# A change to a kernel

A Trainium2 kernel in raw Bass. Each change is traced through the code before it is run; then its result is given, and at the end why.

## The inputs

From the reference program:

~~~python
kernel_name = 'mk_decoder_preln_d1_seqx_r4_5d173c'
~~~

The reference program's inputs, by name, type and shape:

~~~text
x: float32 [8, 512, 256]
ctx_1024: float32 [8, 64, 256]
L0_attn_Wqa: float32 [256, 64]
L0_attn_Wqb: float32 [64, 256]
L0_attn_Wkva: float32 [256, 32]
L0_attn_Wkvb: float32 [32, 128]
L0_attn_Wout: float32 [256, 256]
L0_attn_bout: float32 [256]
L0_xattn_wq: float32 [256, 1024]
L0_xattn_wk: float32 [256, 1024]
L0_xattn_wv: float32 [256, 1024]
L0_xattn_wo: float32 [1024, 256]
L0_xattn_bo: float32 [256]
L0_xattn_w1: float32 [256, 1024]
L0_xattn_b1: float32 [1024]
L0_xattn_w2: float32 [1024, 256]
L0_xattn_b2: float32 [256]
L0_xattn_ln1_g: float32 [256]
L0_xattn_ln1_b: float32 [256]
L0_xattn_ln2_g: float32 [256]
L0_xattn_ln2_b: float32 [256]
L0_ffn_W1: float32 [1024, 256]
L0_ffn_b1: float32 [1024]
L0_ffn_W2: float32 [256, 1024]
L0_ffn_b2: float32 [256]
~~~

## The kernel

This version passes the check below. Parts that the changes do not touch are left out, as marked.

~~~python
from contextlib import ExitStack
import numpy as np
import concourse.bass as bass
from concourse import mybir
F32 = mybir.dt.float32
F32R = mybir.dt.float32r
BF16 = mybir.dt.bfloat16
ALU = mybir.AluOpType
ACT = mybir.ActivationFunctionType
AX_X = mybir.AxisListType.X
P = 128
B = 8
S = 512
TT = S // P
E = 256
C = E // P
H = 16
KVH = 4
G = H // KVH
D = E // H
QL = 64
KVL = 32
R = QL + KVL
# ... lines 24 to 27 left out
CTX = 64
FT = 1024 // P
EPS = 1e-5
ROPE_BASE = 10000.0
# ... lines 32 to 37 stand in the diff
def rope_tables():
    inv = (1.0 / ROPE_BASE ** (np.arange(0, D, 2, dtype=np.float32) / np.float32(D))).astype(np.float32)
    angle = np.outer(inv, np.arange(S, dtype=np.float32)).astype(np.float32)
    cos = np.repeat(np.cos(angle), 2, axis=0)
    sin = np.repeat(np.sin(angle), 2, axis=0)
# ... lines 43 to 58 left out
def project_phase(nc, a, scr):
    with ExitStack() as ctx:
        def sb(name, shape, dt):
            return ctx.enter_context(nc.sbuf_tensor("p1_" + name, shape, dt))
        def ps(name, shape):
            return ctx.enter_context(nc.psum_tensor("p1_" + name, shape, F32))
# ... lines 65 to 71 stand in the diff
        wq = sb("wq", [R, E], F32)
        wq_swap = sb("wq_swap", [R, E], F32)
        wkv = sb("wkv", [R, KVH, D, 2], F32)
        wk = sb("wk", [R, KW], F32)
        wk_swap = sb("wk_swap", [R, KW], F32)
        wv = sb("wv", [R, KW], F32)
        cos = sb("cos", [P, S], F32)
        sin = sb("sin", [P, S], F32)
        eps = sb("eps", [P, TT], F32)
        minus_half = sb("minus_half", [P, TT], F32)
        x = sb("x", [P, 2, TT, E], F32)
        stats = sb("stats", [P, 2, TT, 6], F32)
        mv = sb("mv", [P, 2, TT, 2], F32)
        var = sb("var", [P, 2, TT], F32)
        rstd = sb("rstd", [P, 2, TT], F32)
# ... lines 87 to 92 stand in the diff
        rem = sb("rem", [P, RING, S], F32)
        part = [sb(f"part{i}", [P, RING, S], BF16) for i in range(3)]
        v = sb("v", [P, 2, KVH, TT, 2 * D], F32)
        psT = [ps(f"psT{c}", [P, S]) for c in range(C)]
        psL = ps("psL", [P, S])
        psX = [ps(f"psX{i}", [P, S]) for i in range(2)]
        psR = [ps(f"psR{i}", [P, S]) for i in range(2)]
        psV = ps("psV", [P, TT, KVH, D])
        zeroed = sem("zeroed")
# ... lines 102 to 108 stand in the diff
        rstd_ready = sem("rstd_ready")
        xn_ready = sem("xn_ready")
        T_ready = sem("T_ready")
# ... lines 112 to 117 stand in the diff
        rot_ready = sem("rot_ready")
        hi_ready = sem("hi_ready")
        rem_ready = sem("rem_ready")
        mid_ready = sem("mid_ready")
        parts_ready = sem("parts_ready")
        parts_out = [sem(f"parts_out{i}") for i in range(RING)]
        V_ready = sem("V_ready")
        V_free = sem("V_free")
# ... lines 126 to 129 left out
        def _(sp):
            sp.wait_ge(zeroed, 2)
            sp.sem_inc(zeroed, -2)
            for dst, src in ((wa[:, :, 0:QL], a["L0_attn_Wqa"].rearrange("(c p) r -> p c r", p=P)),
                             (wa[:, :, QL:R], a["L0_attn_Wkva"].rearrange("(c p) r -> p c r", p=P)),
                             (wq[0:QL, :], a["L0_attn_Wqb"]),
# ... lines 136 to 173 stand in the diff
            nc.vector.memset(wkv[:, :, :, :], 0.0).then_inc(zeroed, 1)
            nc.vector.memset(v[:, :, :, :, :], 1.0)
            nc.vector.memset(eps[:, :], EPS)
            nc.vector.memset(minus_half[:, :], -0.5)
# ... lines 178 to 182 left out
            for g in range(KVH):
                cols = slice(g * D, (g + 1) * D)
                src = wkv[:, g, :, 0].rearrange("r (n two) -> r n two", two=2)
                dst = wk_swap[:, cols].rearrange("r (n two) -> r n two", two=2)
                nc.vector.tensor_copy(dst[:, :, 0], src[:, :, 1])
# ... lines 188 to 279 stand in the diff
                            act.sem_inc(V_ready, -1)
                            act.wait_ge(v_out[k], 16)
                            act.sem_inc(v_out[k], -16)
# ... lines 283 to 344 stand in the diff
            return ctx.enter_context(nc.sbuf_tensor("p2_" + name, shape, dt))
        def ps(name, shape):
            return ctx.enter_context(nc.psum_tensor("p2_" + name, shape, F32))
        def sem(name):
            return ctx.enter_context(nc.semaphore("p2_" + name))
        ident = sb("ident", [P, P], F32)
        ident_b = sb("ident_b", [P, P], BF16)
        mask = sb("mask", [P, 2, P], F32)
        mask_b = sb("mask_b", [P, 2, P], BF16)
        qs = sb("qs", [P, 2, H, S], BF16)
        ks = sb("ks", [P, 2, KVH, S], BF16)
# ... lines 356 to 359 left out
        widths = [S - P * j for j in range(TT)]
        starts = [G * sum(widths[:j]) for j in range(TT)]
        probs = sb("probs", [P, 2, G * sum(widths)], F32)
        o = sb("o", [P, 2, S], F32)
        stage = [sb(f"stage{i}", [P, SPLIT], F32) for i in range(2)]
# ... lines 365 to 369 left out
        stack_in = [[sem(f"stack_in{k}_{g}") for g in range(KVH)] for k in range(2)]
# ... lines 371 to 373 left out
        dve_step = sem("dve_step")
        m_ready = sem("m_ready")
# ... lines 376 to 388 stand in the diff
        block = ctx.enter_context(nc.Block())
        @block.sync
        def _(sp):
# ... lines 392 to 403 stand in the diff
                sp.sem_inc(m_ready, -1)
                for i in range(MROWS):
                    row = SROWS + i
                    sp.dma_start(qs[row:row + 1, k].rearrange("o h (t q) -> o (h t) q", t=TT), mparts[i][:, :]
                                 ).then_inc(m_in[k], 16)
            def store(b, g):
                sp.wait_ge(o_ready, 1)
                sp.sem_inc(o_ready, -1)
                for r in range(G):
# ... lines 413 to 419 stand in the diff
                        load(b + 2, k, g)
            for k in range(2):
                for g in range(KVH):
                    load(k, k, g)
# ... lines 424 to 429 left out
            for i in range(2):
                sp.wait_ge(o_out[i], 16 * G)
        @block.vector
        def _(dve):
# ... lines 434 to 437 left out
            nc.vector.tensor_copy(mask_b[:, :, :], mask[:, :, :]).then_inc(consts_pe, 1)
            def maxima(g):
                for i, rp in AUNITS:
                    buf = (i * 2 + rp) % 2
                    h = g * G + 2 * rp
                    dve.wait_ge(A_ready, 1)
                    dve.sem_inc(A_ready, -1)
                    nc.vector.tensor_reduce(mx[:, h:h + 2, i], psA[buf][:, :, 0:P * (i + 1)], AX_X,
                                            ALU.max).then_inc(A_free, 1)
            def parts():
# ... lines 448 to 450 left out
                nc.vector.tensor_copy(mparts[0][:, :], mT).then_inc(dve_step, 1)
                dve.wait_ge(dve_step, 1)
                dve.sem_inc(dve_step, -1)
                nc.vector.tensor_tensor(mrem[:, :], mT, mparts[0][:, :], ALU.subtract).then_inc(dve_step, 1)
                nc.vector.engine_nop().then_inc(A_free, 2)
                dve.wait_ge(dve_step, 1)
                dve.sem_inc(dve_step, -1)
                nc.vector.tensor_copy(mparts[1][:, :], mrem[:, :]).then_inc(dve_step, 1)
                dve.wait_ge(dve_step, 1)
                dve.sem_inc(dve_step, -1)
                nc.vector.tensor_tensor(mparts[2][:, :], mrem[:, :], mparts[1][:, :], ALU.subtract).then_inc(m_ready, 1)
            def batch():
                for g in range(KVH):
                    maxima(g)
                parts()
            batch()
            with dve.Fori(0, B - 1):
# ... lines 468 to 474 stand in the diff
                act.sem_inc(o_out[i], 16 * G)
            def out(g):
                act.wait_ge(O_ready, 1)
                act.sem_inc(O_ready, -1)
                act.wait_ge(o_out[g % 2], 16 * G)
                act.sem_inc(o_out[g % 2], -(16 * G))
                nc.scalar.activation(o[:, g % 2, :], psO[g % 2][:, :], ACT.Copy).then_inc(o_ready, 1)
            with act.Fori(0, B):
                for g in range(KVH):
                    for s, (j, r0, n) in enumerate(SUNITS):
                        w = widths[j]
                        at = starts[j] + r0 * w
                        act.wait_ge(S_ready, 1)
# ... lines 488 to 493 stand in the diff
        @block.tensor
        def _(pe):
# ... lines 496 to 498 left out
            def score_rows(k, g, i, rp):
                buf = (i * 2 + rp) % 2
                pe.wait_ge(A_free, 1)
                pe.sem_inc(A_free, -1)
                n = P * (i + 1)
                for z in range(2):
                    h = g * G + 2 * rp + z
                    nc.tensor.matmul(psA[buf][:, z, 0:n], qs[0:SROWS, k, h, i * P:(i + 1) * P], ks[0:SROWS, k, g, 0:n],
                                     start=True, stop=False)
                    last = nc.tensor.matmul(psA[buf][:, z, n - P:n], ident_b[:, :], mask_b[:, 0, :], start=False, stop=True)
                last.then_inc(A_ready, 1)
            def maxima():
                pe.wait_ge(A_free, 2)
                pe.sem_inc(A_free, -2)
                nc.tensor.transpose(psA[0][0:H * TT, 0, 0:P], mx[:, :, :].rearrange("p h t -> p (h t)"),
                                    ident[:, :]).then_inc(mT_ready, 1)
            def score_cols(k, g, s):
                j, r0, n = SUNITS[s]
                w = widths[j]
                bank = psS[(g * 11 + s) % 2]
# ... lines 519 to 529 stand in the diff
                    last = nc.tensor.matmul(psO[g % 2][32 * r:32 * r + 32, j * P:S], v[:, k, g, j, :],
                                            probs[:, g % 2, at:at + w], start=(j == 0), stop=(j == TT - 1))
                if j == TT - 1:
                    last.then_inc(O_ready, 1)
            def batch(k, has_next):
# ... lines 535 to 539 left out
                        used[0] = n
                pe.wait_ge(m_in[k], 16 * MROWS)
# ... lines 542 to 556 stand in the diff
                                values(k, g - 1, j)
                        if s == 6:
                            exps(first + LAST[0] + 1)
                            values(k, g, 0)
# ... lines 561 to 568 stand in the diff
            for g in range(KVH):
                pe.wait_ge(stack_in[0][g], 16 * NIN)
                pe.sem_inc(stack_in[0][g], -(16 * NIN))
                for i, rp in AUNITS:
# ... lines 573 to 579 left out
def prepare_phase(nc, a, scr, w, cw):
    with ExitStack() as ctx:
        def sb(name, shape, dt):
            return ctx.enter_context(nc.sbuf_tensor("p3_" + name, shape, dt))
        def ps(name, shape):
            return ctx.enter_context(nc.psum_tensor("p3_" + name, shape, F32))
        def sem(name):
            return ctx.enter_context(nc.semaphore("p3_" + name))
        BT = P // CTX
        NTILE = B // BT
        WN = 2048
        ident = sb("ident", [P, P], F32)
        ones = sb("ones", [P, P], F32)
        stage = [sb(f"stage{i}", [P, WN], F32) for i in range(2)]
# ... lines 594 to 599 left out
        eps = sb("eps", [P, 1], F32)
        mhalf = sb("mhalf", [P, XH], F32)
        cx = sb("cx", [P, E], F32)
        stats = sb("stats", [P, 6], F32)
        mv = sb("mv", [P, 2], F32)
        var = sb("var", [P, 1], F32)
        rstd = sb("rstd", [P, 1], F32)
# ... lines 607 to 622 left out
        psV = [ps(f"psV{i}", [P, S]) for i in range(2)]
# ... lines 624 to 629 left out
        stage_in = [sem(f"stage_in{i}") for i in range(2)]
        staged = sem("staged")
        sum_pe = sem("sum_pe")
        total = sem("total")
        step = sem("step")
# ... lines 635 to 647 left out
        pool_step = sem("pool_step")
        cn_ready = sem("cn_ready")
        T_ready = sem("T_ready")
# ... lines 651 to 667 left out
        def _(sp):
            tiles = a["ctx_1024"].rearrange("(t b) s f -> t (b s) f", b=BT)
            def load(t):
                sp.dma_start(cx[:, :], tiles[t]).then_inc(cx_in, 16)
            def store(t):
                for z in range(BT):
                    sp.wait_ge(n_ready, 1)
                    sp.sem_inc(n_ready, -1)
                    for part, src in enumerate((nh, nl)):
                        sp.dma_start(scr["n"][BT * t + z, part], src[:, z].rearrange("p t n -> p (t n)").bitcast(F32)).then_inc(n_out, 16)
            load(0)
            sp.dma_start(ident[:, :], a["ident"]).then_inc(const_in, 16)
            for name, at, n in w["vectors"]:
                sp.dma_start(vecs[at:at + n, :], a[name].rearrange("(c p) -> c p", p=P)).then_inc(small_in, 16)
# ... lines 682 to 684 left out
            for i, (src, cc, _) in enumerate(terns):
                sp.dma_start(stage[i][:, :].rearrange("p (c n) -> p c n", c=cc), src).then_inc(stage_in[i], 16)
            sp.dma_start(sums[:, :], scr["o"][:, :, D, :].rearrange("b h t -> (b h) t")).then_inc(sums_in, 16)
# ... lines 688 to 693 left out
            sp.dma_start(scr["rden"].rearrange("b h t -> (b h) t"), sums[:, :]).then_inc(rden_out, 16)
# ... lines 695 to 706 left out
        def _(pool):
            def of_rows():
                pool.wait_ge(var_ready, 1)
                pool.sem_inc(var_ready, -1)
                nc.gpsimd.tensor_tensor(var[:, :], mv[:, 1:2], eps[:, :], ALU.add).then_inc(pool_step, 1)
                pool.wait_ge(pool_step, 1)
                pool.sem_inc(pool_step, -1)
                nc.gpsimd.tensor_tensor(rstd[:, :], var[:, :], mhalf[:, 0:1], ALU.pow).then_inc(rs_ready, 1)
# ... lines 715 to 896 left out
            def transpose_rows():
                pe.wait_ge(cn_ready, 1)
                pe.sem_inc(cn_ready, -1)
                for c in range(C):
                    last = nc.tensor.transpose(psM[0][:, c * P:(c + 1) * P], cn[:, c * P:(c + 1) * P], ident[:, :])
                last.then_inc(T_ready, 1)
# ... lines 903 to 982 left out
def mix_phase(nc, a, scr, w, out):
    with ExitStack() as ctx:
        def sb(name, shape, dt):
            return ctx.enter_context(nc.sbuf_tensor("p4_" + name, shape, dt))
        def ps(name, shape):
            return ctx.enter_context(nc.psum_tensor("p4_" + name, shape, F32))
        def sem(name):
            return ctx.enter_context(nc.semaphore("p4_" + name))
        RING = 3
        ident = sb("ident", [P, P], F32)
        eps = sb("eps", [P, TT], F32)
# ... lines 994 to 1000 left out
        base = sb("base", [P, TT, E], F32)
        x2 = sb("x2", [P, TT, E], F32)
        stats = sb("stats", [P, TT, 6], F32)
        mv = sb("mv", [P, TT, 2], F32)
        var = sb("var", [P, TT], F32)
        rstd = sb("rstd", [P, TT], F32)
# ... lines 1007 to 1021 left out
        psT = [ps(f"psT{i}", [P, S]) for i in range(C)]
# ... lines 1023 to 1029 left out
        x_in = sem("x_in")
# ... lines 1031 to 1036 left out
        step = sem("step")
        pool_step = sem("pool_step")
# ... lines 1039 to 1043 left out
        T_ready = sem("T_ready")
# ... lines 1045 to 1074 left out
        Q_AT, S_AT, T_AT = FT, FT + XT, FT + 2 * XT
# ... lines 1076 to 1126 left out
            def rsqrt():
                pool.wait_ge(var_ready, 1)
                pool.sem_inc(var_ready, -1)
                nc.gpsimd.tensor_tensor(var[:, :], mv[:, :, 1], eps[:, :], ALU.add).then_inc(pool_step, 1)
                pool.wait_ge(pool_step, 1)
                pool.sem_inc(pool_step, -1)
                nc.gpsimd.tensor_tensor(rstd[:, :], var[:, :], mhalf[:, :], ALU.pow).then_inc(rs_ready, 1)
# ... lines 1134 to 1255 left out
            def normalise(dst, src, sem_):
                dve.wait_ge(rs_ready, 1)
                dve.sem_inc(rs_ready, -1)
                for t in range(TT):
                    last = nc.vector.tensor_scalar(dst[:, t, :], src[:, t, :], mv[:, t, 0:1], rstd[:, t:t + 1],
                                                   ALU.subtract, ALU.mult)
                last.then_inc(sem_, 1)
# ... lines 1263 to 1431 left out
            def transpose_rows():
                pe.wait_ge(z_ready, 1)
                pe.sem_inc(z_ready, -1)
                for t in range(TT):
                    for c in range(C):
                        last = nc.tensor.transpose(psT[c][:, t * P:(t + 1) * P], z[:, t, c * P:(c + 1) * P], ident[:, :])
                last.then_inc(T_ready, 1)
# ... lines 1439 to 1481 left out
                        tile_of(Q_AT + m, fh, fl, w["wq"][0], w["wq"][1], m, q_ready, m == 0)
# ... lines 1483 to 1582 left out
            pe.sem_inc(feat_ready, -C)
            transpose_back(feat_f)
# ... lines 1585 to 1591 stand in the diff
    with ExitStack() as ctx:
        w = mixing_weights(nc, ctx)
# ... lines 1594 to 1598 left out
def mixing_weights(nc, ctx):
    def sb(name, shape, dt):
        return ctx.enter_context(nc.sbuf_tensor("w_" + name, shape, dt))
# ... lines 1602 to 1613 left out
    at = 0
# ... lines 1615 to 1620 left out
    return {name: tuple(ctx.enter_context(nc.sbuf_tensor(f"c_{name}_{part}", [P, k, n], F32R)) for part in ("hi", "lo"))
            for name, k, n in (("wk", C, XI), ("wv", C, XI))}
def split_list(a, w, cw):
# ... lines 1624 to 1626 left out
    def piece(at, n):
        return slice(at, min(at + SPLIT, n))
    return selectors + [(a[source][c * P:(c + 1) * P, piece(at, hi.shape[2])], hi[:, c, piece(at, hi.shape[2])], lo[:, c, piece(at, hi.shape[2])])
            for source, (hi, lo) in (("L0_xattn_wk", cw["wk"]), ("L0_xattn_wv", cw["wv"]),
# ... lines 1631 to 1637 stand in the diff
            return stage[i % 2][:, 0:shape[1] * shape[2]].rearrange("p (t m) -> p t m", t=shape[1])
# ... lines 1639 to 1660 stand in the diff
        "L0_ffn_W1", "L0_ffn_b1", "L0_ffn_W2", "L0_ffn_b2"]
def kernel(**inputs):
# ... lines 1663 to 1680 left out
~~~

## The check

Each version is built for the chip and then run in the instruction-level simulator with its race detector on. The run must end, and the outputs must be finite and agree with the reference within bounds. A version can fail by a data race, a semaphore race, a deadlock, NaN or inf, wrong values, a read of memory that it has not written, or a refusal by the build. The simulator fills memory that was never written with NaN and refuses most reads of bytes that still belong to an earlier tile.

## Change 1, to the kernel above

~~~diff
--- before.py
+++ after.py
@@ -32,6 +32,7 @@
 SCALE = float(D) ** -0.5
 MASKED = -3.0e38
 PAIRS = [(0, 0), (0, 1), (0, 2), (1, 0), (1, 1), (2, 0)]
+PARTS = 3
 SROWS = len(PAIRS) * D
 MROWS = 3
 SPLIT = 512
@@ -65,7 +66,8 @@
         def sem(name):
             return ctx.enter_context(nc.semaphore("p1_" + name))
         UNITS = 3
-        RING = 3
+        RING = UNITS
+        NOUT = (6 * 16, 6 * 16, 3 * 16)
         KW = KVH * D
         ident = sb("ident", [P, P], F32)
         wa = sb("wa", [P, C, R], F32)
@@ -87,6 +89,8 @@
         xn = sb("xn", [P, 2, TT, E], F32)
         xnT = sb("xnT", [P, 2, C, S], F32)
         low = sb("low", [R, 2, S], F32)
+        lowh, lowl = sb("lowh", [R, 2, S], F32R), sb("lowl", [R, 2, S], F32R)
+        wh, wl = sb("wh", [R, 2 * E + 2 * KW], F32R), sb("wl", [R, 2 * E + 2 * KW], F32R)
         xc = sb("xc", [P, RING, S], F32)
         xs = sb("xs", [P, RING, S], F32)
         rot = sb("rot", [P, RING, S], F32)
@@ -102,7 +106,7 @@
         loaded = sem("loaded")
         weights_pe = sem("weights_pe")
         x_in = [sem(f"x_in{k}") for k in range(2)]
-        x_free = [sem(f"x_free{k}") for k in range(2)]
+        x_free = sem("x_free")
         dve_step = sem("dve_step")
         pool_step = sem("pool_step")
         stats_ready = sem("stats_ready")
@@ -112,6 +116,7 @@
         xnT_ready = sem("xnT_ready")
         L_ready = sem("L_ready")
         low_ready = sem("low_ready")
+        low_parts = sem("low_parts")
         XR_ready = sem("XR_ready")
         XR_free = sem("XR_free")
         turned = sem("turned")
@@ -136,38 +141,46 @@
                              (wkv[QL:R, :, :, :].rearrange("r k d z -> r (k d z)"), a["L0_attn_Wkvb"]),
                              (cos[:, :], a["rope"][0]), (sin[:, :], a["rope"][1]), (ident[:, :], a["ident"])):
                 sp.dma_start(dst, src).then_inc(loaded, 16)
-            for k in range(2):
-                sp.dma_start(x[:, k], a["x"][k].rearrange("(t p) f -> p t f", p=P)).then_inc(x_in[k], 16)
+            def load(b, k):
+                sp.dma_start(x[:, k], a["x"][b].rearrange("(t p) f -> p t f", p=P)).then_inc(x_in[k], 16)
             def stores(b, k):
                 sp.wait_ge(v_ready, 1)
                 sp.sem_inc(v_ready, -1)
                 sp.dma_start(scr["v"][b].rearrange("g p n -> p g n"),
                              v[:, k].rearrange("p g t n -> p g (t n)")).then_inc(v_out[k], 16)
                 for u in range(UNITS):
-                    n = (k * UNITS + u) % RING
                     sp.wait_ge(parts_ready, 1)
                     sp.sem_inc(parts_ready, -1)
                     for i in range(3):
                         if u < 2:
-                            sp.dma_start(scr["q"][i, u * P:(u + 1) * P, b, :], part[i][:, n, :]).then_inc(parts_out[n], 16)
+                            for z in range(2):
+                                g = 2 * u + z
+                                sp.dma_start(scr["q"][i, g, :, b, :].rearrange("d (h t) -> h d t", h=G),
+                                             part[i][z * G * D:(z + 1) * G * D, u, :]).then_inc(parts_out[u], 16)
                         else:
-                            sp.dma_start(scr["k"][i, :, b, :], part[i][0:KW, n, :]).then_inc(parts_out[n], 16)
-            with sp.Fori(0, B // 2 - 1) as it:
-                for k in range(2):
-                    sp.wait_ge(x_free[k], 1)
-                    sp.sem_inc(x_free[k], -1)
-                    sp.dma_start(x[:, k], a["x"][2 * it + (2 + k)].rearrange("(t p) f -> p t f", p=P)).then_inc(x_in[k], 16)
+                            sp.dma_start(scr["k"][i, :, b, :], part[i][0:KW, u, :]).then_inc(parts_out[u], 16)
+            for k in range(2):
+                load(k, k)
+            for k in range(2):
+                sp.wait_ge(x_free, 1)
+                sp.sem_inc(x_free, -1)
+                load(2 + k, k)
+            with sp.Fori(0, B // 2 - 2) as it:
                 for k in range(2):
                     stores(2 * it + k, k)
+                    sp.wait_ge(x_free, 1)
+                    sp.sem_inc(x_free, -1)
+                    load(2 * it + (4 + k), k)
             for k in range(2):
-                sp.wait_ge(x_free[k], 1)
-                sp.sem_inc(x_free[k], -1)
+                stores(B - 4 + k, k)
+                sp.wait_ge(x_free, 1)
+                sp.sem_inc(x_free, -1)
             for k in range(2):
                 stores(B - 2 + k, k)
             for k in range(2):
                 sp.wait_ge(v_out[k], 16)
-            for n in range(RING):
-                sp.wait_ge(parts_out[n], 48)
+            for u in range(UNITS):
+                sp.wait_ge(parts_out[u], NOUT[u])
         @block.vector
         def _(dve):
             nc.vector.memset(wq[:, :], 0.0).then_inc(zeroed, 1)
@@ -188,92 +201,126 @@
                 nc.vector.tensor_copy(dst[:, :, 1], src[:, :, 0])
                 nc.vector.tensor_copy(wk[:, cols], wkv[:, g, :, 0])
                 last = nc.vector.tensor_copy(wv[:, cols], wkv[:, g, :, 1])
+            last.then_inc(dve_step, 1)
+            dve.wait_ge(dve_step, 1)
+            dve.sem_inc(dve_step, -1)
+            at = 0
+            for src, n in ((wq, E), (wq_swap, E), (wk, KW), (wk_swap, KW)):
+                nc.vector.tensor_copy(wh[:, at:at + n], src[:, :]).then_inc(dve_step, 1)
+                dve.wait_ge(dve_step, 1)
+                dve.sem_inc(dve_step, -1)
+                last = nc.vector.tensor_tensor(wl[:, at:at + n], src[:, :], wh[:, at:at + n].bitcast(F32), ALU.subtract)
+                at += n
             last.then_inc(weights_pe, 1)
-            with dve.Fori(0, B // 2):
-                for k in range(2):
-                    dve.wait_ge(x_in[k], 16)
-                    dve.sem_inc(x_in[k], -16)
-                    for t in range(TT):
-                        last = nc.vector.bn_stats(stats[:, k, t], x[:, k, t, :])
-                    last.then_inc(dve_step, 1)
-                    dve.wait_ge(dve_step, 1)
-                    dve.sem_inc(dve_step, -1)
-                    for t in range(TT):
-                        last = nc.vector.bn_aggr(mv[:, k, t, :], stats[:, k, t])
-                    last.then_inc(stats_ready, 1)
-                for k in range(2):
-                    dve.wait_ge(rstd_ready, 1)
-                    dve.sem_inc(rstd_ready, -1)
-                    for t in range(TT):
-                        last = nc.vector.tensor_scalar(xn[:, k, t, :], x[:, k, t, :], mv[:, k, t, 0:1],
-                                                       rstd[:, k, t:t + 1], ALU.subtract, ALU.mult)
-                    last.then_inc(xn_ready, 1)
-                    nc.vector.engine_nop().then_inc(x_free[k], 1)
+            def moments(k):
+                dve.wait_ge(x_in[k], 16)
+                dve.sem_inc(x_in[k], -16)
+                for t in range(TT):
+                    last = nc.vector.bn_stats(stats[:, k, t], x[:, k, t, :])
+                last.then_inc(dve_step, 1)
+                dve.wait_ge(dve_step, 1)
+                dve.sem_inc(dve_step, -1)
+                for t in range(TT):
+                    last = nc.vector.bn_aggr(mv[:, k, t, :], stats[:, k, t])
+                last.then_inc(stats_ready, 1)
+            def normalise(k):
+                dve.wait_ge(rstd_ready, 1)
+                dve.sem_inc(rstd_ready, -1)
+                for t in range(TT):
+                    last = nc.vector.tensor_scalar(xn[:, k, t, :], x[:, k, t, :], mv[:, k, t, 0:1],
+                                                   rstd[:, k, t:t + 1], ALU.subtract, ALU.mult)
+                last.then_inc(xn_ready, 1)
+                nc.vector.engine_nop().then_inc(x_free, 1)
+            def low_part(k):
+                dve.wait_ge(low_ready, 1)
+                dve.sem_inc(low_ready, -1)
+                nc.vector.tensor_tensor(lowl[:, k, :], low[:, k, :], lowh[:, k, :].bitcast(F32), ALU.subtract).then_inc(low_parts, 1)
+            def pair(ahead):
                 units = [(k, u) for k in range(2) for u in range(UNITS)]
                 for step in range(len(units) + 2):
                     if step < len(units):
                         k, u = units[step]
-                        n = step % RING
                         rows = P if u < 2 else KW
                         dve.wait_ge(XR_ready, 1)
                         dve.sem_inc(XR_ready, -1)
-                        nc.vector.tensor_tensor(xc[0:rows, n], psX[step % 2][0:rows, :], cos[0:rows, :], ALU.mult)
-                        nc.vector.tensor_tensor(xs[0:rows, n], psR[step % 2][0:rows, :], sin[0:rows, :],
+                        nc.vector.tensor_tensor(xc[0:rows, u], psX[step % 2][0:rows, :], cos[0:rows, :], ALU.mult)
+                        nc.vector.tensor_tensor(xs[0:rows, u], psR[step % 2][0:rows, :], sin[0:rows, :],
                                                 ALU.mult).then_inc(turned, 1)
                         nc.vector.engine_nop().then_inc(XR_free, 1)
                     if 1 <= step <= len(units):
-                        n = (step - 1) % RING
-                        rows = P if units[step - 1][1] < 2 else KW
+                        u = units[step - 1][1]
+                        rows = P if u < 2 else KW
                         dve.wait_ge(hi_ready, 1)
                         dve.sem_inc(hi_ready, -1)
-                        nc.vector.tensor_tensor(rem[0:rows, n], rot[0:rows, n], part[0][0:rows, n],
+                        nc.vector.tensor_tensor(rem[0:rows, u], rot[0:rows, u], part[0][0:rows, u],
                                                 ALU.subtract).then_inc(rem_ready, 1)
                     if step >= 2:
-                        n = (step - 2) % RING
-                        rows = P if units[step - 2][1] < 2 else KW
+                        u = units[step - 2][1]
+                        rows = P if u < 2 else KW
                         dve.wait_ge(mid_ready, 1)
                         dve.sem_inc(mid_ready, -1)
-                        nc.vector.tensor_tensor(part[2][0:rows, n], rem[0:rows, n], part[1][0:rows, n],
+                        nc.vector.tensor_tensor(part[2][0:rows, u], rem[0:rows, u], part[1][0:rows, u],
                                                 ALU.subtract).then_inc(parts_ready, 1)
+                    if step == 0:
+                        low_part(1)
+                    if ahead and step < 2:
+                        moments(step)
+                    elif ahead and step < 4:
+                        normalise(step - 2)
+                if ahead:
+                    low_part(0)
+            for k in range(2):
+                moments(k)
+            for k in range(2):
+                normalise(k)
+            low_part(0)
+            with dve.Fori(0, B // 2 - 1):
+                pair(True)
+            pair(False)
         @block.gpsimd
         def _(pool):
-            with pool.Fori(0, B // 2):
-                for k in range(2):
-                    pool.wait_ge(stats_ready, 1)
-                    pool.sem_inc(stats_ready, -1)
-                    nc.gpsimd.tensor_tensor(var[:, k], mv[:, k, :, 1], eps[:, :], ALU.add).then_inc(pool_step, 1)
-                    pool.wait_ge(pool_step, 1)
-                    pool.sem_inc(pool_step, -1)
-                    nc.gpsimd.tensor_tensor(rstd[:, k], var[:, k], minus_half[:, :], ALU.pow).then_inc(rstd_ready, 1)
-                for k in range(2):
-                    for u in range(UNITS):
-                        n = (k * UNITS + u) % RING
-                        rows = P if u < 2 else KW
-                        pool.wait_ge(turned, 1)
-                        pool.sem_inc(turned, -1)
-                        nc.gpsimd.tensor_tensor(rot[0:rows, n], xc[0:rows, n], xs[0:rows, n],
-                                                ALU.add).then_inc(rot_ready, 1)
+            def rsqrt(k):
+                pool.wait_ge(stats_ready, 1)
+                pool.sem_inc(stats_ready, -1)
+                nc.gpsimd.tensor_tensor(var[:, k], mv[:, k, :, 1], eps[:, :], ALU.add).then_inc(pool_step, 1)
+                pool.wait_ge(pool_step, 1)
+                pool.sem_inc(pool_step, -1)
+                nc.gpsimd.tensor_tensor(rstd[:, k], var[:, k], minus_half[:, :], ALU.pow).then_inc(rstd_ready, 1)
+            def pair(ahead):
+                for step in range(2 * UNITS):
+                    u = step % UNITS
+                    rows = P if u < 2 else KW
+                    pool.wait_ge(turned, 1)
+                    pool.sem_inc(turned, -1)
+                    nc.gpsimd.tensor_tensor(rot[0:rows, u], xc[0:rows, u], xs[0:rows, u], ALU.add).then_inc(rot_ready, 1)
+                    if ahead and step < 2:
+                        rsqrt(step)
+            for k in range(2):
+                rsqrt(k)
+            with pool.Fori(0, B // 2 - 1):
+                pair(True)
+            pair(False)
         @block.scalar
         def _(act):
-            for n in range(RING):
-                act.sem_inc(parts_out[n], 48)
+            for u in range(UNITS):
+                act.sem_inc(parts_out[u], NOUT[u])
             for k in range(2):
                 act.sem_inc(v_out[k], 16)
-            with act.Fori(0, B // 2):
-                for k in range(2):
-                    act.wait_ge(T_ready, 1)
-                    act.sem_inc(T_ready, -1)
-                    nc.scalar.activation(xnT[:, k, 0, :], psT[0][:, :], ACT.Copy)
-                    nc.scalar.activation(xnT[:, k, 1, :], psT[1][:, :], ACT.Copy).then_inc(xnT_ready, 1)
-                for k in range(2):
-                    act.wait_ge(L_ready, 1)
-                    act.sem_inc(L_ready, -1)
-                    nc.scalar.activation(low[:, k, :], psL[0:R, :], ACT.Copy).then_inc(low_ready, 1)
+            def transposed(k):
+                act.wait_ge(T_ready, 1)
+                act.sem_inc(T_ready, -1)
+                nc.scalar.activation(xnT[:, k, 0, :], psT[0][:, :], ACT.Copy)
+                nc.scalar.activation(xnT[:, k, 1, :], psT[1][:, :], ACT.Copy).then_inc(xnT_ready, 1)
+            def low_rank(k):
+                act.wait_ge(L_ready, 1)
+                act.sem_inc(L_ready, -1)
+                nc.scalar.activation(low[:, k, :], psL[0:R, :], ACT.Copy)
+                nc.scalar.activation(lowh[:, k, :], psL[0:R, :], ACT.Copy).then_inc(low_ready, 1)
+            def pair(ahead):
                 units = [(k, u) for k in range(2) for u in range(UNITS)]
                 for step in range(len(units) + 1):
                     if step < len(units):
                         k, u = units[step]
-                        n = step % RING
                         rows = P if u < 2 else KW
                         if u == 0:
                             act.wait_ge(V_ready, 1)
@@ -283,62 +330,96 @@
                             nc.scalar.activation(v[:, k, :, :, 0:D].rearrange("p g t d -> p t g d"), psV[:, :, :, :],
                                                  ACT.Copy).then_inc(V_free, 1)
                             act.drain().then_inc(v_ready, 1)
+                        if step == 0:
+                            low_rank(1)
+                        if ahead and step == 4:
+                            transposed(0)
+                        if ahead and step == 5:
+                            transposed(1)
                         act.wait_ge(rot_ready, 1)
                         act.sem_inc(rot_ready, -1)
-                        act.wait_ge(parts_out[n], 48)
-                        act.sem_inc(parts_out[n], -48)
-                        nc.scalar.activation(part[0][0:rows, n], rot[0:rows, n], ACT.Copy).then_inc(hi_ready, 1)
+                        act.wait_ge(parts_out[u], NOUT[u])
+                        act.sem_inc(parts_out[u], -(NOUT[u]))
+                        nc.scalar.activation(part[0][0:rows, u], rot[0:rows, u], ACT.Copy).then_inc(hi_ready, 1)
                     if step >= 1:
-                        n = (step - 1) % RING
-                        rows = P if units[step - 1][1] < 2 else KW
+                        u = units[step - 1][1]
+                        rows = P if u < 2 else KW
                         act.wait_ge(rem_ready, 1)
                         act.sem_inc(rem_ready, -1)
-                        nc.scalar.activation(part[1][0:rows, n], rem[0:rows, n], ACT.Copy).then_inc(mid_ready, 1)
+                        nc.scalar.activation(part[1][0:rows, u], rem[0:rows, u], ACT.Copy).then_inc(mid_ready, 1)
+                if ahead:
+                    low_rank(0)
+            for k in range(2):
+                transposed(k)
+            low_rank(0)
+            with act.Fori(0, B // 2 - 1):
+                pair(True)
+            pair(False)
         @block.tensor
         def _(pe):
             pe.wait_ge(weights_pe, 1)
             pe.sem_inc(weights_pe, -1)
             pe.sem_inc(XR_free, 2)
             pe.sem_inc(V_free, 1)
-            with pe.Fori(0, B // 2):
-                for k in range(2):
-                    pe.wait_ge(xn_ready, 1)
-                    pe.sem_inc(xn_ready, -1)
-                    if k == 1:
-                        pe.wait_ge(xnT_ready, 1)
-                        pe.sem_inc(xnT_ready, -1)
-                    for t in range(TT):
-                        for c in range(C):
-                            last = nc.tensor.transpose(psT[c][:, t * P:(t + 1) * P], xn[:, k, t, c * P:(c + 1) * P],
-                                                       ident[:, :])
-                    last.then_inc(T_ready, 1)
-                for k in range(2):
-                    if k == 1:
-                        pe.wait_ge(xnT_ready, 1)
-                        pe.sem_inc(xnT_ready, -1)
-                        pe.wait_ge(low_ready, 1)
-                        pe.sem_inc(low_ready, -1)
+            def transpose_rows(k):
+                pe.wait_ge(xn_ready, 1)
+                pe.sem_inc(xn_ready, -1)
+                for t in range(TT):
                     for c in range(C):
-                        last = nc.tensor.matmul(psL[0:R, :], wa[:, c, :], xnT[:, k, c, :], start=(c == 0), stop=(c == C - 1))
-                    last.then_inc(L_ready, 1)
-                for k in range(2):
-                    if k == 1:
-                        pe.wait_ge(low_ready, 1)
-                        pe.sem_inc(low_ready, -1)
-                    pe.wait_ge(V_free, 1)
-                    pe.sem_inc(V_free, -1)
-                    for t in range(TT):
-                        last = nc.tensor.matmul(psV[:, t, :, :].rearrange("p g d -> p (g d)"), low[:, k, t * P:(t + 1) * P],
-                                                wv[:, :], start=True, stop=True)
-                    last.then_inc(V_ready, 1)
-                    for u in range(UNITS):
-                        i = (k * UNITS + u) % 2
-                        rows = P if u < 2 else KW
-                        w, ws = (wq[:, u * P:(u + 1) * P], wq_swap[:, u * P:(u + 1) * P]) if u < 2 else (wk[:, :], wk_swap[:, :])
-                        pe.wait_ge(XR_free, 1)
-                        pe.sem_inc(XR_free, -1)
-                        nc.tensor.matmul(psX[i][0:rows, :], w, low[:, k, :], start=True, stop=True)
-                        nc.tensor.matmul(psR[i][0:rows, :], ws, low[:, k, :], start=True, stop=True).then_inc(XR_ready, 1)
+                        last = nc.tensor.transpose(psT[c][:, t * P:(t + 1) * P], xn[:, k, t, c * P:(c + 1) * P], ident[:, :])
+                last.then_inc(T_ready, 1)
+                pe.wait_ge(xnT_ready, 1)
+                pe.sem_inc(xnT_ready, -1)
+            def low_rank(k):
+                for c in range(C):
+                    last = nc.tensor.matmul(psL[0:R, :], wa[:, c, :], xnT[:, k, c, :], start=(c == 0), stop=(c == C - 1))
+                last.then_inc(L_ready, 1)
+            def values(k):
+                pe.wait_ge(V_free, 1)
+                pe.sem_inc(V_free, -1)
+                for t in range(TT):
+                    last = nc.tensor.matmul(psV[:, t, :, :].rearrange("p g d -> p (g d)"), low[:, k, t * P:(t + 1) * P],
+                                            wv[:, :], start=True, stop=True)
+                last.then_inc(V_ready, 1)
+            def unit(step):
+                k, u = divmod(step, UNITS)
+                rows = P if u < 2 else KW
+                at, twin = (u * P, E + u * P) if u < 2 else (2 * E, 2 * E + KW)
+                pe.wait_ge(XR_free, 1)
+                pe.sem_inc(XR_free, -1)
+                for bank, col in ((psX, at), (psR, twin)):
+                    out = bank[step % 2][0:rows, :]
+                    cols = slice(col, col + rows)
+                    nc.tensor.matmul(out, wh[:, cols], lowh[:, k, :], start=True, stop=False)
+                    nc.tensor.matmul(out, wl[:, cols], lowh[:, k, :], start=False, stop=False)
+                    last = nc.tensor.matmul(out, wh[:, cols], lowl[:, k, :], start=False, stop=True)
+                last.then_inc(XR_ready, 1)
+            def pair(ahead):
+                pe.wait_ge(low_parts, 1)
+                pe.sem_inc(low_parts, -1)
+                values(0)
+                low_rank(1)
+                unit(0)
+                unit(1)
+                unit(2)
+                pe.wait_ge(low_parts, 1)
+                pe.sem_inc(low_parts, -1)
+                values(1)
+                unit(3)
+                if ahead:
+                    transpose_rows(0)
+                unit(4)
+                if ahead:
+                    transpose_rows(1)
+                unit(5)
+                if ahead:
+                    low_rank(0)
+            for k in range(2):
+                transpose_rows(k)
+            low_rank(0)
+            with pe.Fori(0, B // 2 - 1):
+                pair(True)
+            pair(False)
 def attend_phase(nc, a, scr, splits):
     with ExitStack() as ctx:
         def sb(name, shape, dt):
@@ -376,13 +457,17 @@
         m_in = [sem(f"m_in{k}") for k in range(2)]
         S_ready = sem("S_ready")
         exp_done = sem("exp_done")
+        tile_done = sem("tile_done")
+        masked = sem("masked")
         O_ready = sem("O_ready")
         o_ready = sem("o_ready")
         o_out = [sem(f"o_out{i}") for i in range(2)]
         stage_in = [sem(f"stage_in{i}") for i in range(2)]
         hi_done = sem("hi_done")
         lo_done = sem("lo_done")
-        NIN = 2 * len(PAIRS) + 1
+        EARLY = 15
+        SPLIT_BATCHES = -(-(len(splits) - EARLY) // (KVH * TT // 2))
+        NIN = 2 * PARTS + 1
         SUNITS = [(0, r, 1) for r in range(G)] + [(1, r, 1) for r in range(G)] + [(2, 0, 2), (2, 2, 2), (3, 0, 4)]
         LAST = [3, 7, 9, 10]
         AUNITS = [(i, rp) for i in range(TT) for rp in range(G // 2)]
@@ -392,12 +477,14 @@
             for dst, src in ((ident[:, :], a["ident"]), (mask[:, 0, :], a["mask"][0]), (mask[:, 1, :], a["mask"][1])):
                 sp.dma_start(dst, src).then_inc(loaded, 16)
             def load(b, k, g):
-                for row, (pq, pk) in enumerate(PAIRS):
-                    rows = slice(row * D, (row + 1) * D)
-                    sp.dma_start(qs[rows, k, g * G:(g + 1) * G, :],
-                                 scr["q"][pq, g * G * D:(g + 1) * G * D, b, :].rearrange("(h d) t -> d h t", d=D)
-                                 ).then_inc(stack_in[k][g], 16)
-                    sp.dma_start(ks[rows, k, g, :], scr["k"][pk, g * D:(g + 1) * D, b, :]).then_inc(stack_in[k][g], 16)
+                row = 0
+                for pq in range(PARTS):
+                    n = sum(p == pq for p, _ in PAIRS)
+                    rows = slice(row * D, (row + n) * D)
+                    sp.dma_start(qs[rows, k, g * G:(g + 1) * G, :].rearrange("p h t -> p (h t)"),
+                                 scr["q"][pq, g, :, b, :].unsqueeze(0).broadcast_to([n, D, G * S])).then_inc(stack_in[k][g], 16)
+                    sp.dma_start(ks[rows, k, g, :], scr["k"][0:n, g * D:(g + 1) * D, b, :]).then_inc(stack_in[k][g], 16)
+                    row += n
                 sp.dma_start(v[:, k, g].rearrange("p t n -> p (t n)"), scr["v"][b, g]).then_inc(stack_in[k][g], 16)
             def maxima(k):
                 sp.wait_ge(m_ready, 1)
@@ -413,7 +500,7 @@
                     sp.dma_start(scr["o"][b, g * G + r], o[32 * r:32 * r + D + 1, g % 2, :]).then_inc(o_out[g % 2], 16)
             def batch(b, k, refill, has_next):
                 for g in range(KVH):
-                    if g == KVH - 1 and has_next:
+                    if g == KVH - 2 and has_next:
                         maxima(1 - k)
                     store(b, g)
                     if refill:
@@ -468,7 +555,27 @@
                 batch()
         @block.gpsimd
         def _(pool):
-            split_weights(nc, pool, stage, stage_in, hi_done, lo_done, splits)
+            def causal(g, j):
+                square = probs[:, g % 2, starts[j]:starts[j] + G * widths[j]].rearrange("p (r q) -> p r q", r=G)[:, :, 0:P]
+                pool.wait_ge(tile_done, 1)
+                pool.sem_inc(tile_done, -1)
+                nc.gpsimd.affine_select(square, square, [[0, G], [1, P]], ALU.is_ge, 0.0, base=0, channel_multiplier=-1
+                                        ).then_inc(masked, 1)
+            weight, pieces = weight_splitter(nc, pool, stage, stage_in, hi_done, lo_done, splits)
+            done = EARLY
+            for i in range(EARLY):
+                weight(i)
+            for _b in range(SPLIT_BATCHES):
+                for g in range(KVH):
+                    for j in range(TT):
+                        causal(g, j)
+                        if j in (0, TT - 1) and done < pieces:
+                            weight(done)
+                            done += 1
+            with pool.Fori(SPLIT_BATCHES, B):
+                for g in range(KVH):
+                    for j in range(TT):
+                        causal(g, j)
         @block.scalar
         def _(act):
             for i in range(2):
@@ -488,6 +595,8 @@
                         act.sem_inc(S_ready, -1)
                         nc.scalar.activation(probs[:, g % 2, at:at + n * w], psS[(g * 11 + s) % 2][:, 0:n * w], ACT.Exp,
                                              scale=SCALE).then_inc(exp_done, 1)
+                        if s in LAST:
+                            act.drain().then_inc(tile_done, 1)
                         if s == 4 and g >= 1:
                             out(g - 1)
                 out(KVH - 1)
@@ -519,11 +628,12 @@
                 key = ks[0:SROWS + MROWS, k, g, j * P:(j + 1) * P]
                 for z in range(n):
                     h = g * G + r0 + z
-                    nc.tensor.matmul(bank[:, z * w:(z + 1) * w], key, qs[0:SROWS + MROWS, k, h, j * P:S],
-                                     start=True, stop=False)
-                    last = nc.tensor.matmul(bank[:, z * w:z * w + P], ident_b[:, :], mask_b[:, 1, :], start=False, stop=True)
+                    last = nc.tensor.matmul(bank[:, z * w:(z + 1) * w], key, qs[0:SROWS + MROWS, k, h, j * P:S],
+                                            start=True, stop=True)
                 last.then_inc(S_ready, 1)
             def values(k, g, j):
+                pe.wait_ge(masked, 1)
+                pe.sem_inc(masked, -1)
                 w = widths[j]
                 for r in range(G):
                     at = starts[j] + r * w
@@ -542,15 +652,18 @@
                 pe.sem_inc(m_in[k], -(16 * MROWS))
                 for g in range(KVH):
                     first = g * len(SUNITS)
-                    if has_next:
-                        pe.wait_ge(stack_in[1 - k][g], 16 * NIN)
-                        pe.sem_inc(stack_in[1 - k][g], -(16 * NIN))
                     for s in range(len(SUNITS)):
                         if first + s >= 2:
                             exps(first + s - 1)
                         score_cols(k, g, s)
-                        if has_next and s < len(AUNITS):
-                            score_rows(1 - k, g, *AUNITS[s])
+                        ag, au = divmod(first + s, len(AUNITS))
+                        if has_next and ag < KVH:
+                            if au == 0:
+                                pe.wait_ge(stack_in[1 - k][ag], 16 * NIN)
+                                pe.sem_inc(stack_in[1 - k][ag], -(16 * NIN))
+                            score_rows(1 - k, ag, *AUNITS[au])
+                        if has_next and first + s == KVH * len(AUNITS) + 1:
+                            maxima()
                         if s == 1 and g >= 1:
                             for j in (2, 3):
                                 exps(first - len(SUNITS) + LAST[j] + 1)
@@ -561,8 +674,6 @@
                         if s == 9:
                             exps(first + LAST[1] + 1)
                             values(k, g, 1)
-                    if g == KVH - 1 and has_next:
-                        maxima()
                 for j in (2, 3):
                     exps(KVH * len(SUNITS) - len(SUNITS) + LAST[j] + 1)
                     values(k, KVH - 1, j)
@@ -1585,7 +1696,7 @@
 def decoder_block(nc, a, out):
     def dram(name, shape, dt=F32):
         return nc.dram_tensor(name, shape, dt).ap()
-    scr = {"q": dram("q_parts", [3, H * D, B, S], BF16), "k": dram("k_parts", [3, KVH * D, B, S], BF16),
+    scr = {"q": dram("q_parts", [3, KVH, D, B, G * S], BF16), "k": dram("k_parts", [3, KVH * D, B, S], BF16),
            "v": dram("v_ones", [B, KVH, P, TT * 2 * D]), "o": dram("o_sums", [B, H, D + 1, S]),
            "rden": dram("rden", [B, H, S]), "n": dram("n_parts", [B, 2, P, XT * E])}
     project_phase(nc, a, scr)
@@ -1631,7 +1742,7 @@
                                      ("L0_attn_Wout", w["wout"]), ("L0_xattn_w1", w["w1"]), ("L0_xattn_w2", w["w2"]),
                                      ("L0_xattn_wq", w["wq"]))
             for c in range(hi.shape[1]) for at in range(0, hi.shape[2], SPLIT)]
-def split_weights(nc, pool, stage, stage_in, hi_done, lo_done, splits):
+def weight_splitter(nc, pool, stage, stage_in, hi_done, lo_done, splits):
     def staged(i):
         shape = splits[i][0].shape
         if len(shape) == 3:
@@ -1639,22 +1750,23 @@
         return stage[i % 2][:, 0:shape[1]]
     def load(i):
         pool.dma_start(staged(i), splits[i][0]).then_inc(stage_in[i % 2], 16)
-    load(0)
-    for i, (src, hi, lo) in enumerate(splits):
+    def weight(i):
+        _, hi, lo = splits[i]
         if i + 1 < len(splits):
             if i >= 1:
                 pool.wait_ge(lo_done, 1)
                 pool.sem_inc(lo_done, -1)
             load(i + 1)
-        whole = staged(i)
         pool.wait_ge(stage_in[i % 2], 16 * (i // 2 + 1))
         if lo is None:
-            nc.gpsimd.tensor_copy(hi, whole).then_inc(lo_done, 1)
-            continue
-        nc.gpsimd.tensor_copy(hi, whole).then_inc(hi_done, 1)
+            nc.gpsimd.tensor_copy(hi, staged(i)).then_inc(lo_done, 1)
+            return
+        nc.gpsimd.tensor_copy(hi, staged(i)).then_inc(hi_done, 1)
         pool.wait_ge(hi_done, 1)
         pool.sem_inc(hi_done, -1)
-        nc.gpsimd.tensor_tensor(lo, whole, hi.bitcast(F32), ALU.subtract).then_inc(lo_done, 1)
+        nc.gpsimd.tensor_tensor(lo, staged(i), hi.bitcast(F32), ALU.subtract).then_inc(lo_done, 1)
+    load(0)
+    return weight, len(splits)
 _INS = ["x", "ctx_1024", "L0_attn_Wqa", "L0_attn_Wqb", "L0_attn_Wkva", "L0_attn_Wkvb", "L0_attn_Wout", "L0_attn_bout",
         "L0_xattn_wq", "L0_xattn_wk", "L0_xattn_wv", "L0_xattn_wo", "L0_xattn_bo", "L0_xattn_w1", "L0_xattn_b1",
         "L0_xattn_w2", "L0_xattn_b2", "L0_xattn_ln1_g", "L0_xattn_ln1_b", "L0_xattn_ln2_g", "L0_xattn_ln2_b",
~~~

### Trace

1. Hunks in order.
- `PARTS = 3`; `RING = UNITS`; `NOUT` = 96, 96, 48.
- New `lowh`, `lowl` and `wh`, `wl` in F32R. `x_free` becomes one semaphore; `low_parts` is new.
- SP (phase 1): loads two batches ahead, and q parts are stored per group.
- DVE: weight split; `moments`, `normalise`, `low_part`, `pair`. Pool, ACT and PE are reordered to match. Rope matmuls become three F32R products.
- Attend: `tile_done`, `masked`, `NIN = 7`; `load` uses broadcasts; `maxima(1 - k)` moves to g == 2; pool gains `causal` and interleaved weights; score rows are packed into the first 32 slots; the mask matmul goes.
- `scr["q"]` becomes [3, KVH, D, B, G*S]; the splitter becomes a closure.

2. Are the weights complete before use? `wh` has 2*256+2*64 = 640 columns, at 0, 256, 512 and 576. `unit` uses `u*P`, `E + u*P`, `2*E` and `2*E + KW`, which match. `wq` and `wkv` are zeroed outside their loaded rows. DVE waits on `dve_step` before reading `wq_swap` and `wk`, and again before each `wl` subtract. `weights_pe` follows the last subtract. The growth is 2*4096 + 2*2560 = 13312 bytes in a phase of roughly 75 KiB, so space closes.

3. Are the F32R matmuls legal? Stationary is [96, 128] or [96, 64], moving is [96, 512], and output is one 2 KiB bank: within the limits the Trainium skill gives for a matmul and a PSUM bank. Operands are written as F32R by the copy, the activation and the subtract. Start is True, False, False per bank, with groups in psX and psR finished one after the other. PSUM stays at 2+1+2+2+1 = 8 banks.

4. Can `psL` or `low` be overwritten early? Prologue: PE `low_rank(0)` raises `L_ready`; ACT copies `low` and `lowh`, then `low_ready`; DVE makes `lowl`, then `low_parts`. PE's pair begins with `pe.wait_ge(low_parts, 1)`, so `low_rank(1)` writes `psL` after both ACT reads. The second `low_parts` wait comes before `values(1)`, so the later `low_rank(0)` is also safe. ACT's new `low[:, 0]` follows `L_ready`, raised by PE after `unit(0)`–`unit(2)` and `values(0)`; matmuls complete in program order by the Trainium skill's TensorE page. No two `low_parts` increments overlap: each needs an `L_ready` that PE raises after the previous wait.

5. Does the software pipeline deadlock? A middle pair, step by step:
- Step 0: PE issues `values(0)`, `low_rank(1)`, units 0 and 1. ACT takes V, then `low_rank(1)`, then waits rot. DVE turns unit 0, takes `low_part(1)`, then `moments(0)`. Pool adds rot 0, then `rsqrt(0)`.
- Step 1: `moments(1)`, then pool `rsqrt(1)`.
- Step 2: DVE finishes part 0, then `normalise(0)`.
- Step 3: PE had `low_parts`, `values(1)`, `unit(3)`, then waits `xn_ready`, already due from step 2. DVE runs `normalise(1)`.
- Step 4: ACT `transposed(0)` precedes its rot wait and releases PE to `unit(4)`.
- Step 5: `transposed(1)` releases `unit(5)`.
- End: PE `low_rank(0)`, ACT `low_rank(0)`, DVE `low_part(0)`.
No wait points forward into its own consequence.

6. Does SP balance? `x_free` increments: 2 in the prologue plus 3 pairs of 2, which is 8. SP waits: 2, then 2 trips of 2, then 2, also 8. Loads are batches 0 to 7. In pair 0, `moments(0)` needs batch 2, loaded before the loop. In pair 1 it needs batch 4, loaded after `stores(0, 0)` and pair 0's first `normalise`. `stores(0, 0)` needs unit 2 parts at DVE step 4, which do not wait on batch 4. ACT step 3 needs `parts_out[0]` at 96, posted by six stores of unit 0. The last trip waits 96, 96, 48 in the closing loop. No hang here.

7. Are ring slots reused safely? Slot u at step s+3: DVE has seen hi(s) at step s+1, which follows rot(s) and thus pool's read of `xc` and `xs`. `rem` is rewritten at s+4, after mid(s). `part[0]` and `part[1]` follow the `parts_out[u]` wait, and `part[2]` follows mid. `xn[:, k]` is rewritten after `low_part(0)`, which trails both transposes. These all close.

8. Does the q layout agree between phases? A store takes 64 rows h*16+d into [4, 16, 512] h, d, t, landing at d, then h*512+t. `load` reads [16, 2048] into `qs` as (h t). Copies: pq 0 three times against k parts 0, 1, 2; pq 1 twice against 0, 1; pq 2 once against 0. That reproduces `PAIRS` at rows 0, 48 and 80. DMA sides have different ranks but equal counts; the existing maxima DMA, [1, 64, 128] from `mparts`, shows the builder takes such a form. DMAs per group: 3+3+1 = 7 = `NIN`.

9. Does the mask select the right half? Partition is key, column is query from `j * P`. The value is q − p, kept when at least 0, which is key ≤ query. The view [P, 4, w][:, :, 0:128] covers the diagonal square of each head, as `at = starts[j] + r * w` does. GpSimd touches SBUF only. Unmasked future scores go through Exp before being zeroed; an inf would need an excess over the row maximum above about 88/0.25 = 350, implausible for normalised inputs.

10. Who orders probs? ACT drains after s = 3, 7, 9, 10 and raises `tile_done`; pool selects and raises `masked`; PE takes one per `values`. PE's order is (g,0) at s = 6, (g,1) at 9, (g,2) and (g,3) at next s = 1, or at the batch's end for the last group: the same as pool's. Totals are 16 per batch on each side. ACT's rewrite for g+2 follows an `S_ready` that PE raises after `values(g, 3)`, itself after the select.

11. Can pool stall the others? Weights wait only on pool's own DMAs and semaphores. Static batches plus `Fori(SPLIT_BATCHES, B)` make 8 while its range is not empty, and `SPLIT_BATCHES` is at most 8 if the list has at most 79 pieces; part of the list is left out, but nothing printed suggests so many. Eight weights per batch matches the divisor. `load(i + 1)` still follows piece i−1.

12. Does the earlier row-max work deadlock? Slots 0 to 31 cover four groups of eight. `stack_in[1 - k][3]` is loaded after `store(b - 1, 3)`, which SP reaches before batch b. PE `maxima` is at slot 33 (g = 3, s = 0); SP waits `m_ready` before `store(b, 2)`, whose O arrives at slot 34. ACT's `out(3)` needs only `store(b, 1)`, already issued. DVE's parts need the slot 33 transpose, not SP. The m rows of `qs[1 - k]` were last read in batch b−1, whose group 3 is already stored.

13. Weighing: no fault was found. The riskiest access is the in-place select on `probs`, closed by `act.drain().then_inc(tile_done, 1)` before it and `pe.wait_ge(masked, 1)` after it. Residual doubt lies in the builder's handling of the broadcast DMA and `affine_select`. The forecast is a pass.

Verdict before the run: it passes the check (chance of passing: 82 in 100).

### Result

The version passed the check.

## Why change 1 passed

A near version failed with a semaphore race:

~~~text
SemaphoreRace: DVE (I-425) waits for semaphore $103 p1_x_in >= 16, which can be met by SP (I-61) (incremented it to 16) and also by SP (I-62) (incremented it to 32): on hardware the wait may pass after either.
~~~

From that version to this one:

~~~diff
--- before.py
+++ after.py
@@ -106,5 +106,5 @@
         loaded = sem("loaded")
         weights_pe = sem("weights_pe")
-        x_in = sem("x_in")
+        x_in = [sem(f"x_in{k}") for k in range(2)]
         x_free = sem("x_free")
         dve_step = sem("dve_step")
@@ -143,5 +143,5 @@
                 sp.dma_start(dst, src).then_inc(loaded, 16)
             def load(b, k):
-                sp.dma_start(x[:, k], a["x"][b].rearrange("(t p) f -> p t f", p=P)).then_inc(x_in, 16)
+                sp.dma_start(x[:, k], a["x"][b].rearrange("(t p) f -> p t f", p=P)).then_inc(x_in[k], 16)
             def stores(b, k):
                 sp.wait_ge(v_ready, 1)
@@ -214,6 +214,6 @@
             last.then_inc(weights_pe, 1)
             def moments(k):
-                dve.wait_ge(x_in, 16)
-                dve.sem_inc(x_in, -16)
+                dve.wait_ge(x_in[k], 16)
+                dve.sem_inc(x_in[k], -16)
                 for t in range(TT):
                     last = nc.vector.bn_stats(stats[:, k, t], x[:, k, t, :])
~~~

One place where the pipeline could have broken is the x loads, which, as before the change, fill two slots ahead of their consumer. In the prologue SP runs `load(0, 0)` and `load(1, 1)` with no wait between them, so two DMAs are in flight at once, and `moments(0)` must pass only when batch 0 has landed. The line that keeps this right is `x_in = [sem(f"x_in{k}") for k in range(2)]`, with `dve.wait_ge(x_in[k], 16)`.

The near version used one `x_in` for both. Its message names a DVE wait for `p1_x_in >= 16` that SP I-61 (to 16) and I-62 (to 32) can both meet. These are likely the two prologue loads. The DMA page states the rule behind it: each DMA's 16 increments come from engines that finish independently, so with two DMAs on one semaphore a count of 16 does not say whose data landed; it asks for one semaphore per in-flight slot.

With one semaphore per slot, the next load into slot k follows an `x_free` wait. `normalise(k)` posts `x_free` after `moments(k)` has taken its 16, so each `x_in[k]` holds one load at a time. The shared `x_free` is safe: DVE alone increments it, in the order k = 0, 1 in which SP takes it.

On a chip. No chip run of this version is shown, and a pass in the simulator leaves that open.

The trace in hindsight. The forecast was right. Step 6 came nearest: it counted eight `x_free` increments and eight waits and placed the loads of batches 2 and 4 before their `moments`. It did not say why `x_in` stays per slot while `x_free` is shared, which is the risk the near version shows. Step 11's "at most 79 pieces" recounts correctly as the bound for a `SPLIT_BATCHES` of at most 8: 15 + 8 × 8 = 79; the list is partly left out, so that step rests on unseen lines. Step 13 chose the `probs` select as riskiest; its ordering holds. The pass settles, for the build and simulator, the doubts over the broadcast DMA and `affine_select`.

To carry over. When a change issues DMA loads into two slots ahead of a consumer that waits for them one at a time, check that each in-flight slot has its own completion semaphore and that a slot's next load is ordered after the wait for its previous count, or after the increments that wait counted.
